# A change to a kernel

A Trainium2 kernel in raw Bass. Each change is traced through the code before it is run; then its result is given, and at the end why.

## The inputs

From the reference program:

~~~python
kernel_name = 'mk_vit_tower_d1_tok_img256_r4_a581df'
~~~

The reference program's inputs, by name, type and shape:

~~~text
x: float32 [16, 3, 224, 224]
L0_tok_W_embed: float32 [192, 64]
L0_tok_b_embed: float32 [64]
L0_tok_W_gcn: float32 [3, 64, 64]
L0_tok_b_gcn: float32 [3, 64]
L0_tok_W_out: float32 [64, 64]
L0_tok_b_out: float32 [64]
L0_tok_edge_index: int32 [2, 3024]
L0_attn_Win: float32 [64, 64]
L0_attn_bin_: float32 [64]
L0_attn_Wout: float32 [64, 64]
L0_attn_bout: float32 [64]
L0_attn_A: float32 [4, 64, 64]
L0_attn_Bm: float32 [4, 64, 64]
L0_attn_Cm: float32 [4, 64, 64]
L0_attn_Dm: float32 [4, 64, 64]
L0_ffn_attention_mask: float32 [8, 1, 1, 1024]
L0_ffn_wr: float32 [64, 1]
L0_ffn_br: float32 [1]
L0_ffn_w1: float32 [64, 256]
L0_ffn_b1: float32 [256]
L0_ffn_w2: float32 [256, 64]
L0_ffn_b2: float32 [64]
~~~

## The kernel

This version passes the check below. Parts that the changes do not touch are left out, as marked.

~~~python
from contextlib import ExitStack
import concourse.bass as bass
from concourse import mybir
F32 = mybir.dt.float32
BF16 = mybir.dt.bfloat16
I32 = mybir.dt.int32
ALU = mybir.AluOpType
ACT = mybir.ActivationFunctionType
AX = mybir.AxisListType
NB = 16
NP = NB // 2
HP = NP // 2
GRID = 28
N = GRID * GRID
TT = 112
NT = N // TT
HN = N // 2
CH = 64
LC = 28
NCH = N // LC
NG = 3
NL = 4
NE = 4 * GRID * (GRID - 1)
EC = 28
EP = NE // EC
ZW = 3 * LC + 4
QB = CH + 1
LEVELS = 5
KK = N // 2 - 1
UNITS = 2 * NT
EPS = 1e-5
RADIX = [29, 26, 23, 20, 17, 14, 11, 8, 5, 2, 0]
BW = TT + 2 * GRID
YB0 = 4
HALVES = 2 * NP
GH = GRID // 2
CHECK = 2
LATE = NP - 2
FIRST = 3
STEPS = 2 * NL
ORDER = {(4, 1): (5, 0), (5, 0): (4, 1)}
DVE_N = 5
def tower(nc, x, w_embed, b_embed, w_gcn, b_gcn, w_tok, b_tok, edges, w_in, b_in, w_out, b_out,
          A, B, C, D, wr, br, w1, b1, w2, b2,
          c_ident, c_tri, c_sum, c_pos, c_digit, c_edges, c_band, c_deg, out):
    ctx = ExitStack()
    with ctx:
        def sb(name, shape, dt=F32):
            return ctx.enter_context(nc.sbuf_tensor(name, shape, dt))
        def sem(name):
            return ctx.enter_context(nc.semaphore(name))
        PS = ctx.enter_context(nc.psum_tensor("PS", [128, 8, 512], F32))
        TOK = NT * NB * CH
        UC = sb("UC", [128, NP, N])
        UCF = UC[:, :, :].rearrange("p g n -> p (g n)")
        BIG = sb("BIG", [128, 2 * TOK])
        T = BIG[0:TT, 0:TOK].rearrange("p (k b c) -> p k b c", k=NT, b=NB)
        RES = BIG[0:TT, TOK:].rearrange("p (k b c) -> p k b c", k=NT, b=NB)
        HW = BIG[0:TT, 0:TOK].rearrange("p (k g m) -> p k g m", k=NT, g=NP)
        XP = BIG[0:84, 0:7168].rearrange("p (s g q) -> p s g q", s=4, g=GH)
        IOTA = BIG[:, 0:N]
        EF = BIG[0:EP, N:N + 2 * EC].rearrange("p (s j) -> p s j", s=2)
        CM = sb("CM", [128, NT * N])
        ADJ = CM[0:TT, :].rearrange("p (k n) -> p k n", k=NT)
        RW = CM[:, 0:LC * 128].rearrange("p (q n) -> p q n", q=LC)
        QC = (LC + 1) * QB
        Q = [BIG[0:CH, TOK + QC * l:TOK + QC * l + QC].rearrange("p (q c) -> p q c", c=QB) for l in range(NL - 1)]
        Q.append(CM[0:CH, 3328:3328 + QC].rearrange("p (q c) -> p q c", c=QB))
        r0 = TOK + 3 * QC
        PNN = BIG[0:CH, r0:r0 + 512].rearrange("p (l c) -> p l c", l=NL)
        tri_f = BIG[0:TT, r0 + 1024:r0 + 1024 + TT]
        EI = BIG[0:EP, r0 + 1136:r0 + 1192].bitcast(I32)
        EC_GRID = BIG[0:EP, r0 + 1192:r0 + 1248].bitcast(I32)
        PAR = CM[0:CH, 0:2048].rearrange("p (m l c) -> p m l c", m=4, l=NL)
        WIO = CM[0:CH, 2048:2304].rearrange("p (m c) -> p m c", m=2)
        PP = CM[0:CH, 2304:3328].rearrange("p (t k l c) -> p t k l c", t=2, k=2, l=NL)
        WOT = CM[0:CH, 3328 + QC:3328 + QC + 64]
        XS = sb("XS", [128, 2 * 2 * 1792])
        XIN = XS[0:84, :].rearrange("p (s w) -> p s w", s=2)
        AGG = XS[:, 0:2 * N].rearrange("p (s n) -> p s n", s=2)
        RZ = XS[:, 0:LC * ZW].rearrange("p (q z) -> p q z", q=LC)
        HID = XS[:, 0:8 * N].rearrange("p (s c n) -> p s c n", s=2, c=4)
        few = XS[0:TT, 8 * N:8 * N + TT].rearrange("p (k b) -> p k b", k=NT)
        XTB = sb("XTB", [128, 2 * 3 * HN])
        XT = XTB[:, :].rearrange("p (s c g i) -> p s c g i", s=2, c=3, g=GH)
        ONE = XTB[:, :].bitcast(BF16)
        EYEW = ONE[0:TT, 0:2 * N]
        OSRC = ONE[0:EP, 2 * N:4 * N].rearrange("p (s n) -> p s n", s=2)
        ODST = ONE[0:EP, 4 * N:4 * N + 2 * HN].rearrange("p (s n) -> p s n", s=2)
        DIAG = XTB[0:TT, 0:N].rearrange("p (k t) -> p k t", k=NT)
        GEL = XTB[0:TT, 0:1024].rearrange("p (s c) -> p s c", s=2)
        R = sb("R", [128, NL, LC, QB])
        RF = R[:, :, :, :].rearrange("p l q c -> p (l q c)")
        W1 = RF[:, 0:512].rearrange("p (q m) -> p q m", q=4)
        W2 = RF[:, 512:1024].rearrange("p (q m) -> p q m", q=4)
        WR = RF[:, 1024:2048].rearrange("p (g d b) -> p g d b", g=NP, d=8)
        SWS = sb("SWS", [128, NL, LEVELS, 128])
        SWD = sb("SWD", [128, NL, 2, CH])
        SWO = sb("SWO", [128, NL, 64])
        POS = sb("POS", [128, N])
        ST = POS[0:TT, 0:672].rearrange("p (h u s) -> p h u s", h=2, s=6)
        IDENT = sb("IDENT", [128, 128])
        II = sb("II", [64, 128])
        CEN = sb("CEN", [64, 128])
        TRI = sb("TRI", [TT, 2 * TT], BF16)
        SUMM = sb("SUMM", [128, 129])
        DIG = sb("DIG", [128, len(RADIX)], I32)
        ONES = sb("ONES", [128, 129])
        BAND = sb("BAND", [TT, BW])
        WE = sb("WE", [128, 3, 128])
        WG = sb("WG", [128, NG, 128])
        WL = sb("WL", [128, 3, 128])
        BIAS = sb("BIAS", [128, 10])
        BROW = sb("BROW", [TT, 5, CH])
        DG = sb("DG", [TT, 4, NT])
        DROW = sb("DROW", [128, N])
        NE_ = sb("NE_", [EP, 2])
        FLAG = sb("FLAG", [1, 1], I32)
        LNS = sb("LNS", [TT, 6, 56])
        MEAN = sb("MEAN", [TT, 2, 56])
        RSTD = sb("RSTD", [TT, 2, 56])
        SC = sb("SC", [128, 2, HP, LC + 1])
        SX = sb("SX", [128, HP, LC])
        ZS = sb("ZS", [64, 2, HP * LC])
        ZT = sb("ZT", [TT, 2, NT, 8])
        EJ = sb("EJ", [64, 4, TT])
        WROW = CM[:, 0:N]
        JUNK = CM[:, N:2 * N]
        GTR = CM[0:NB, 2 * N:3 * N]
        EQR = CM[0:NB, 3 * N:4 * N]
        KEY = sb("KEY", [128, 4], I32)
        CNT = sb("CNT", [128, 2])
        PREF = sb("PREF", [128, 2], I32)
        WTOK = sb("WTOK", [TT, NT, NB])
        GEB = sb("GEB", [TT, 2, NT, NB], BF16)
        GSUM = sb("GSUM", [TT, NB])
        GSB = sb("GSB", [TT, NB], BF16)
        WM = sb("WM", [TT, NT, NB])
        first_in = sem("first_in")
        emb_in = sem("emb_in")
        graph_in = sem("graph_in")
        par_in = sem("par_in")
        wts_in = sem("wts_in")
        late_in = sem("late_in")
        mlp_in = sem("mlp_in")
        wr_set = sem("wr_set")
        zeroed = sem("zeroed")
        x_in = [sem("x_in0"), sem("x_in1")]
        perm_a = sem("perm_a")
        perm_p = sem("perm_p")
        flag_mm = sem("flag_mm")
        flag_set = sem("flag_set")
        pre_mm = sem("pre_mm")
        pre_ev = sem("pre_ev")
        eye_set = sem("eye_set")
        hot = sem("hot")
# ... lines 157 to 159 left out
        dg_set = sem("dg_set")
# ... lines 161 to 166 left out
        emb_t = sem("emb_t")
        emb_tv = sem("emb_tv")
# ... lines 169 to 211 left out
        def bank():
            return PS[:, 4 + len(prep) % 4, :]
        def product(mms, copies, after):
            prep.append((mms, copies, after))
            return len(prep) - 1
        def level():
            level_end.append(len(prep))
            return len(prep) - 1
        def layers(ap):
            return ap.rearrange("p (l c) -> p l c", l=NL)
        def blocks(dst, src):
            return [(dst(slice(64 * a, 64 * a + 64), a), src(slice(64 * a, 64 * a + 64))) for a in range(2)]
        def build_prep():
# ... lines 225 to 240 left out
            while m < LC + 1:
# ... lines 242 to 256 left out
                if w <= 7:
                    level()
                last = len(prep) - 1
                turn = 1 - turn
                m *= 2
# ... lines 262 to 282 left out
                    c = bank()
                    o = c[:, 0:7 * QB].rearrange("p (q c) -> p q c", q=7)
                    product([(o, PAR[:, 1, l, :], Q[l][:, q:q + 7, :])], [(R[:, l, q:q + 7, :], o)], powers)
                last = level()
        build_prep()
        NPREP = len(prep)
        def prep_level(i):
            lo = level_end[i - 1] if 0 < i <= len(level_end) else 0
            if i >= len(level_end):
                return range(0)
            return range(lo, level_end[i])
        x_v = x.rearrange("b c (g i) w -> b (c g) (i w)", i=8)
        out_v = out.rearrange("b (k p) c -> p k b c", p=TT)
        halves = [slice(0, 64), slice(64, 128)]
        emb_loads = [(WE[s, :, s], w_embed.rearrange("(c q) m -> q c m", c=3)) for s in halves]
        emb_loads += [(BIAS[s, 0:1], b_embed.unsqueeze(1)) for s in halves] + [(POS[:, :], c_pos)]
        graph_loads = [
            (EI, edges.rearrange("s (p j) -> p s j", p=EP)), (EC_GRID, c_edges.rearrange("s (p j) -> p s j", p=EP)),
            (DG[:, 0, :], c_deg), (BAND[:, :], c_band),
        ]
        par_loads = [(PAR[:, m, :, 64 * a:64 * a + 64], w.rearrange("l n c -> n l c"))
                     for m, w, n in ((0, A, 1), (1, B, 2), (2, C, 1), (3, D, 2)) for a in range(n)]
        par_loads += [(WIO[:, j, 64 * a:64 * a + 64], w) for j, w in enumerate((w_in, w_out)) for a in range(2)]
        wts_loads = []
        for s in halves:
            wts_loads += [
                (WG[s, :, s], w_gcn.rearrange("l c m -> c l m")), (BIAS[s, 1:4], b_gcn.rearrange("l c -> c l")),
                (WL[s, 0, s], w_tok), (BIAS[s, 4:8], b1.rearrange("(q c) -> c q", c=64)), (BIAS[s, 9:10], wr),
            ]
        late_loads = [
            (tri_f, c_tri), (SUMM[:, :], c_sum), (DIG[:, :], c_digit),
            (BROW[:, 0, :], b_tok.partition_broadcast(TT)), (BROW[:, 1, :], b_in.partition_broadcast(TT)),
            (BROW[:, 2, :], b_out.partition_broadcast(TT)), (BROW[:, 3, :], b2.partition_broadcast(TT)),
            (BROW[:, 4, :], b2.partition_broadcast(TT)),
            (BIAS[:, 8:9], br.partition_broadcast(128)),
        ]
        def turned(r, h):
            if r < 2:
                return (2 * h + r) * NT
            q, h = ORDER.get((r - 1, h), (r - 1, h))
            return (q + 1) * UNITS + h * NT
        def normed(eng, q, h, k):
            q, h = ORDER.get((q, h), (q, h))
            if k < DVE_N:
                eng.wait_ge(t_ready, (2 * q + h) * DVE_N + k + 1)
            else:
                eng.wait_ge(t_ready_p, (2 * q + h) * (NT - DVE_N) + k - DVE_N + 1)
        ACT_E, POOL_E = [0, 1, 2], [3]
        def permuted(eng, e):
            n = e // 4
            if e % 4 in ACT_E:
                eng.wait_ge(perm_a, len(ACT_E) * n + ACT_E.index(e % 4) + 1)
            else:
                eng.wait_ge(perm_p, n + 1)
        def permute(eng, copy, e, done):
            g = e // 2
            eng.wait_ge(x_in[g % 2], 32 * (g // 2 + 1))
            if e >= 4:
                eng.wait_ge(emb_t, 3 * (e - 3))
            src = XIN[:, g % 2, :].rearrange("p (a g j) -> p g a j", a=16, g=GRID)
            copy(XP[:, e % 4, :, :].rearrange("p g (a j) -> p g a j", a=16),
                 src[:, GH * (e % 2):GH * (e % 2) + GH]).then_inc(done, 1)
        @block.sync
        def _(sp):
            def load_pair(g):
                for a in range(2):
                    sp.dma_start(XIN[:, g % 2, a * 1792:a * 1792 + 1792], x_v[2 * g + a]).then_inc(x_in[g % 2], 16)
            sp.dma_start(IDENT[:, :], c_ident).then_inc(first_in, 16)
            load_pair(0)
            sp.wait_ge(zeroed, 1)
            for dst, src in emb_loads:
                sp.dma_start(dst, src, allow_slow_non_contiguous=True).then_inc(emb_in, 16)
            for dst, src in par_loads[0:6]:
                sp.dma_start(dst, src).then_inc(par_in, 16)
            load_pair(1)
            for dst, src in par_loads[6:]:
                sp.dma_start(dst, src).then_inc(par_in, 16)
            for dst, src in graph_loads:
                sp.dma_start(dst, src).then_inc(graph_in, 16)
            sp.wait_ge(zeroed, 2)
            for dst, src in wts_loads:
                sp.dma_start(dst, src, allow_slow_non_contiguous=True).then_inc(wts_in, 16)
            for g in range(2, NP):
                permuted(sp, 2 * g - 4)
                permuted(sp, 2 * g - 3)
                load_pair(g)
            for l in range(NL):
                if l > 0:
                    sp.wait_ge(sconv_mm, 2 * l)
                else:
                    sp.wait_ge(zeroed, 3)
                    sp.wait_ge(pre_ev, NPREP)
                for a, s in enumerate(halves):
                    sp.dma_start(RW[s, :, 64 * a:64 * a + 64], R[s, l, :, 0:CH]).then_inc(taps_in, 16)
            sp.wait_ge(zeroed, 4)
            for s in halves:
                sp.dma_start(W1[s, :, s], w1.rearrange("c (q m) -> c q m", m=64)).then_inc(mlp_in, 16)
                sp.dma_start(W2[s, :, s], w2.rearrange("(q c) m -> c q m", c=64)).then_inc(mlp_in, 16)
            for g in range(LATE):
                sp.wait_ge(o_done, g + 1)
                for a in range(2):
                    sp.dma_start(out_v[:, :, 2 * g + a, :], T[:, :, 2 * g + a, :]).then_inc(stored, 16)
            for g in range(LATE, NP):
                for s in range(2):
                    sp.wait_ge(o_done, LATE + 2 * (g - LATE) + s + 1)
                    for a in range(2):
                        k = slice(4 * s, 4 if s == 0 else NT)
                        sp.dma_start(out_v[:, k, 2 * g + a, :], T[:, k, 2 * g + a, :]).then_inc(stored, 16)
            sp.wait_ge(stored, 16 * (NB + 2 * (NP - LATE)))
        @block.tensor
        def _(pe):
            mm = nc.tensor.matmul
            SXF = SX[:, :, :].rearrange("p g c -> p (g c)")
            def degree_rows(after):
                pe.wait_ge(dg_set, after)
                for k in range(NT):
                    last = mm(PS[:, 6 + k // 4, TT * (k % 4):TT * (k % 4) + TT], ONES[0:TT, 0:128], DIAG[:, k, :],
                              start=True, stop=True)
                last.then_inc(row_mm, 1)
            def grid_check(done):
                pe.wait_ge(pre_ev, done)
                pe.wait_ge(flag_mm, 1)
                mm(PS[0:1, 5, 0:1], ONES[0:EP, 0:1], NE_[:, 0:1], start=True, stop=True).then_inc(flag_mm, 1)
                degree_rows(1)
                pe.wait_ge(row_ev, 1)
                pe.wait_ge(flag_set, 1)
            def patches(e):
                permuted(pe, e)
                if e == 0:
                    pe.wait_ge(first_in, 16)
                for q in range(3):
                    if e > 0:
                        if q == 1:
                            pe.wait_ge(emb_tw, e)
                        else:
                            pe.wait_ge(emb_tv, 2 * e - 1 + q // 2)
                    for t in range(5 if q < 2 else 4):
                        last = nc.tensor.transpose(PS[:, q, 84 * t:84 * t + 84], XP[:, e % 4, 5 * q + t, :], IDENT[0:84, 0:84])
                    last.then_inc(emb_t, 1)
            def embed(e):
                pe.wait_ge(emb_tv, 2 * e + 2)
                pe.wait_ge(emb_tw, e + 1)
                if e > 0:
                    pe.wait_ge(emb_ev, e)
                for c in range(3):
                    last = mm(PS[:, 3, 0:HN], WE[:, c, :], XT[:, e % 2, c, :, :], start=(c == 0), stop=(c == 2))
                last.then_inc(emb_mm, 1)
            def prepare(i):
                for n in prep_level(i):
                    mms, _, after = prep[n]
                    need = max(after, n - 4)
                    if need >= 0:
                        pe.wait_ge(pre_ev, need + 1)
                    for o, lhsT, rhs in mms:
                        last = mm(o, lhsT, rhs, start=True, stop=True)
                    last.then_inc(pre_mm, 1)
            patches(0)
            pe.wait_ge(emb_in, 16 * len(emb_loads))
            for e in range(HALVES):
                if e + 1 < HALVES:
                    patches(e + 1)
                embed(e)
                if e == 0:
                    pe.wait_ge(par_in, 16 * len(par_loads))
                    pe.wait_ge(zeroed, 2)
                prepare(e)
                if e == CHECK:
                    grid_check(level_end[e])
            for i in range(HALVES, len(level_end)):
                prepare(i)
            pe.wait_ge(emb_ev, HALVES)
            pe.wait_ge(pre_ev, NPREP)
            pe.wait_ge(wts_in, 16 * len(wts_loads))
            pe.wait_ge(graph_in, 16 * len(graph_loads))
            other_graph = nc.tensor.value_load(FLAG[0:1, 0:1], min_val=0, max_val=2 * NE)
            with nc.tensor.If(other_graph > 0):
                pe.wait_ge(eye_set, 1)
                for s in range(2):
# ... lines 461 to 467 left out
                    with nc.tensor.Fori(0, EC // 2) as c:
                        for j in range(2):
                            pe.wait_ge(hot, c * 2 + (s * EC + j + 1))
                            for k in range(NT):
                                last = mm(PS[0:TT, k, 0:HN], OSRC[:, j, TT * k:TT * k + TT], ODST[:, j, :],
# ... lines 473 to 512 left out
            def token_major(n, h, k, w):
                for g in range(HP):
                    last = mm(PS[0:TT, n % 2, 128 * g:128 * g + 128], UC[:, HP * h + g, TT * k:TT * k + TT],
                              w, start=True, stop=True)
                last.then_inc(tok_mm, 1)
            def h1_units(h, k0, k1):
                for k in range(k0, k1):
                    n = h * UNITS + k
                    pe.wait_ge(h_ready, (NG - 1) * NP + HP * (h + 1))
                    if n >= 2:
                        pe.wait_ge(tok_ev, n - 1)
                    token_major(n, h, k, WL[:, 0, :])
            def last_aggregates(sparse):
                aggregate(NG - 1, sparse, 0, HP)
                for i in range(HP):
                    h1_units(0, 2 * i, min(2 * i + 2, NT))
                    aggregate(NG - 1, sparse, HP + i, HP + i + 1)
# ... lines 530 to 557 left out
            def win_units(h):
                for k in range(NT):
                    n = h * UNITS + NT + k
                    pe.wait_ge(uc_ready, turned(0, h) + k + 1)
                    pe.wait_ge(tok_ev, n - 1)
                    token_major(n, h, k, WL[:, 1, :])
            def mixer_input(h):
                transposes(0, h)
                win_units(h)
                transposes(1, h)
# ... lines 568 to 580 left out
            def output_taps(s, p0, p1):
                l, h = s // 2, s % 2
                for p in range(p0, min(p1, LC)):
                    if p == 0:
                        pe.wait_ge(toep, l + 1)
                        if s > 1:
                            pe.wait_ge(zt_ev, s - 1)
                    last = mm(PS[0:64, 4 + h, 0:TT], RZ[:, p, 0:64], UCF[:, HP * N * h + LC - 1 - p:HP * N * (h + 1):LC],
                              start=(p == 0), stop=(p == LC - 1))
                    if p == LC - 1:
                        last.then_inc(zconv_mm, 1)
            def scan(s, r):
                sh = 1 << (r - 1)
                pe.wait_ge(scan_ev, (LEVELS + 1) * s + r)
                o = PS[:, 6 + r % 2, 0:TT].rearrange("p (g c) -> p g c", g=HP)
                mm(o, IDENT[:, :], SC[:, (r - 1) % 2, :, 1:LC + 1], start=True, stop=True)
                mm(o[:, :, sh:LC], SWS[:, s // 2, r - 1, :], SC[:, (r - 1) % 2, :, 1:LC + 1 - sh],
                   start=False, stop=True, skip_group_check=True).then_inc(scan_mm, 1)
            def z_states(s):
                pe.wait_ge(scan_ev, (LEVELS + 1) * (s + 1))
                mm(PS[0:64, 4 + s % 2, 0:TT], SWO[:, s // 2, :], SXF, start=False, stop=True,
                   skip_group_check=True).then_inc(z_mm, 1)
            def z_tokens(s):
                pe.wait_ge(z_ev, s + 1)
                zv = ZS[:, :, :].rearrange("p a (g k c) -> p c k g a", g=HP, c=4)
                for c in range(4):
                    last = mm(PS[0:TT, 4 + s % 2, 128:128 + 8 * NT], EJ[:, c, :], zv[:, c], start=(c == 0), stop=(c == 3))
                last.then_inc(zt_mm, 1)
            def advance(s):
                for r in range(1, LEVELS + 1):
                    output_taps(s, 6 * r - 6, 6 * r)
                    scan(s, r)
                z_states(s)
                z_tokens(s)
            def direct(s, k):
                l, h = s // 2, s % 2
                n = 2 * UNITS + s * NT + k
                pe.wait_ge(tok_ev, n - 1)
                token_major(n, h, k, SWD[:, l, :, :])
            def project(h, k):
                w = h * NT + k
                pe.wait_ge(uc_ready, turned(5, h) + k + 1)
                if w >= 2:
                    pe.wait_ge(w_ev, w - 1)
                if h == 1:
                    pe.wait_ge(uc_ready, turned(5, h) + NT)
                for g in range(HP):
                    last = mm(PS[0:TT, 6 + w % 2, 128 * g:128 * g + 128], UC[:, HP * h + g, TT * k:TT * k + TT],
                              WL[:, 2, :], start=True, stop=True)
                last.then_inc(w_mm, 1)
# ... lines 631 to 649 left out
            def radix(r):
                pe.wait_ge(cnt_rd, r + 1)
                mm(PS[:, 7, 0:1], SUMM[:, 0:128], CNT[:, 1:2], start=True, stop=True).then_inc(rad_mm, 1)
            def masks():
                pe.wait_ge(msk_rd, 1)
# ... lines 655 to 666 left out
                mm(o, TRI[:, TT:2 * TT], GSB[:, :].unsqueeze(1).broadcast_to([TT, NT, NB]), start=False, stop=True,
                   skip_group_check=True).then_inc(msk_mm, 1)
            def up(g, q):
                for s in range(2):
                    n = 8 * g + 2 * q + s
                    if n >= 4:
                        pe.wait_ge(f_ev, n - 3)
                    else:
                        pe.wait_ge(tok_ev, 6 * UNITS)
                    mm(PS[:, n % 4, 0:HN], W1[:, q, :], UC[:, g, HN * s:HN * s + HN],
                       start=True, stop=True).then_inc(f_mm, 1)
            def down(g, s):
                n = 2 * g + s
                pe.wait_ge(f_ev, 8 * g + 8)
                if n >= 2:
                    pe.wait_ge(y_ev, n if g == LATE else n - 1)
                for k in range(4 * s, min(4 * s + 4, NT)):
                    for q in range(4):
                        last = mm(PS[0:TT, YB0 + s, 128 * (k - 4 * s):128 * (k - 4 * s) + 128],
                                  HID[:, g % 2, q, TT * k:TT * k + TT], W2[:, q, :], start=(q == 0), stop=(q == 3))
                last.then_inc(y_mm, 1)
            def pair(g, part):
                if part < 2:
                    up(g, 2 * part)
                    up(g, 2 * part + 1)
                else:
                    down(g, part - 2)
# ... lines 694 to 707 left out
                for g in range(NP):
                    last = mm(PS[:, 6 + s, 0:HN], WR[:, g, :, :].rearrange("p d b -> p (d b)"), UC[:, g, HN * s:HN * s + HN],
                              start=(g == 0), stop=(g == NP - 1))
            last.then_inc(r_mm, 1)
            r = 0
            for g in range(FIRST, NP):
                for part in range(4):
                    pair(g, part)
                    if r < len(RADIX):
                        radix(r)
                    elif r == len(RADIX):
                        masks()
                    r += 1
        @block.scalar
        def _(act):
            for e in range(-2, HALVES):
                if e + 2 < HALVES and (e + 2) % 4 in ACT_E:
                    permute(act, nc.scalar.copy, e + 2, perm_a)
                if e < 0:
                    continue
                if e >= 2:
                    act.wait_ge(emb_mm, e - 1)
                for q in (0, 2):
                    act.wait_ge(emb_t, 3 * e + q + 1)
                    n = 5 if q < 2 else 4
                    nc.scalar.copy(XT[:, e % 2, :, 5 * q:5 * q + n, :],
                                   PS[:, q, 0:84 * n].rearrange("p (g c i) -> p c g i", g=n, c=3)).then_inc(emb_tv, 1)
            act.wait_ge(wts_in, 16 * len(wts_loads))
            for l in range(NG):
                for g in range(NP):
                    n = l * NP + g
                    act.wait_ge(agg_sc, n + 1)
                    nc.scalar.activation(UC[:, g, :], AGG[:, n % 2, :], ACT.Relu,
                                         bias=BIAS[:, 1 + l:2 + l]).then_inc(h_ready, 1)
            def to_uc(r, h, k0=0, k1=NT):
                for k in range(k0, k1):
                    n = turned(r, h) + k
                    act.wait_ge(tp_mm, n + 1)
                    nc.scalar.copy(UC[:, HP * h:HP * h + HP, TT * k:TT * k + TT],
                                   PS[:, (6 if r >= 5 and h == 1 else 2) + n % 2, 0:HP * TT].rearrange("p (g t) -> p g t", g=HP))\
                        .then_inc(uc_ready, 1)
            to_uc(0, 0)
            to_uc(1, 0)
            def scan(s, r):
                if r == 0:
                    act.wait_ge(sconv_mm, s + 1)
                else:
                    act.wait_ge(scan_mm, LEVELS * s + r)
                src = PS[:, 6 + r % 2, 0:TT].rearrange("p (g c) -> p g c", g=HP)
                if r < LEVELS:
                    nc.scalar.copy(SC[:, r % 2, :, 1:LC + 1], src).then_inc(scan_ev, 1)
                else:
                    nc.scalar.copy(SX[:, :, 1:LC], src[:, :, 0:LC - 1]).then_inc(scan_ev, 1)
            def z_out(s):
                act.wait_ge(z_mm, s + 1)
                for a in range(2):
                    rows = slice(32 * a, 32 * a + 32)
                    ins = nc.scalar.copy(ZS[rows, a, :], PS[rows, 4 + s % 2, 0:TT])
                ins.then_inc(z_ev, 1)
            def z_tokens(s):
                act.wait_ge(zt_mm, s + 1)
                if s > 1:
                    act.wait_ge(tok_ev, 2 * UNITS + (s - 1) * NT)
                nc.scalar.copy(ZT[:, s % 2, :, :].rearrange("p k b -> p (k b)"),
                               PS[0:TT, 4 + s % 2, 128:128 + 8 * NT]).then_inc(zt_ev, 1)
            def advance(s):
                for r in range(LEVELS + 1):
                    scan(s, r)
                z_out(s)
                z_tokens(s)
            def gelu(s, k):
                n = 2 * UNITS + s * NT + k
                u = s * NT + k
                act.wait_ge(tok_mm, n + 1)
                if u >= 2:
                    act.wait_ge(gel_used, u - 1)
                for b in range(8):
                    ins = nc.scalar.activation(GEL[:, n % 2, CH * b:CH * b + CH], PS[0:TT, n % 2, CH * b:CH * b + CH],
                                               ACT.Gelu, bias=ZT[:, s % 2, k, b:b + 1])
                ins.then_inc(tok_ev, 1)
            act.wait_ge(zeroed, 3)
            advance(0)
            to_uc(0, 1)
            to_uc(1, 1)
            for s in range(STEPS):
                act.wait_ge(zt_ev, s + 1)
                for k in range(NT):
                    gelu(s, k)
                    if s > 0 and k < 3:
                        to_uc((s - 1) // 2 + 2, (s - 1) % 2, (0, 2, 5)[k], (2, 5, NT)[k])
                if s + 1 < STEPS:
                    advance(s + 1)
            def mlp_gelu(g):
                if g >= 2:
                    act.wait_ge(y_mm, 2 * g - 2)
                for q in range(4):
                    for s in range(2):
                        n = 8 * g + 2 * q + s
                        act.wait_ge(f_mm, n + 1)
                        nc.scalar.activation(HID[:, g % 2, q, HN * s:HN * s + HN], PS[:, n % 4, 0:HN],
                                             ACT.Gelu_apprx_tanh, bias=BIAS[:, 4 + q:5 + q]).then_inc(f_ev, 1)
            def y_out(g, s):
                nk, k0 = (4 if s == 0 else 3), 4 * s
                act.wait_ge(y_mm, 2 * g + s + 1)
                if s == 0:
                    act.wait_ge(res_b, 3 + g // HP)
                nc.scalar.copy(T[:, k0:k0 + nk, 2 * g:2 * g + 2, :].rearrange("p k a c -> p k (a c)"),
                               PS[0:TT, YB0 + s, 0:128 * nk].rearrange("p (k m) -> p k m", k=nk)).then_inc(y_ev, 1)
            to_uc(6, 0)
# ... lines 817 to 822 left out
                    y_out(g, 1)
                if g == 0:
                    to_uc(5, 1)
        @block.gpsimd
        def _(pool):
            chain = [0]
            def link(ins):
                chain[0] += 1
                ins.then_inc(pool_ch, 1)
                pool.wait_ge(pool_ch, chain[0])
            g_ = nc.gpsimd
            g_.memset(WE[:, :, :], 0.0)
            g_.memset(BIAS[:, :], 0.0).then_inc(zeroed, 1)
            g_.memset(ONES[:, 0:128], 1.0)
            g_.memset(ONES[:, 128:129], 1.0 / CH)
            pool.wait_ge(first_in, 16)
            g_.tensor_copy(II[:, 0:64], IDENT[0:64, 0:64])
            g_.tensor_copy(II[:, 64:128], IDENT[0:64, 0:64])
            for a in range(2):
                g_.tensor_scalar(CEN[:, 64 * a:64 * a + 64], IDENT[0:64, 0:64], -1.0 / CH, None, ALU.add)
            for l in range(NL):
                g_.tensor_copy(Q[l][:, 0, 0:CH], IDENT[0:64, 0:64])
            g_.memset(WG[:, :, :], 0.0)
            g_.memset(WL[:, :, :], 0.0)
            g_.memset(SWD[:, :, :, :], 0.0)
            g_.memset(SWO[:, :, :], 0.0)
            link(g_.memset(SWS[:, :, :, :], 0.0))
            g_.memset(TRI[:, TT:2 * TT], 1.0).then_inc(zeroed, 1)
            pool.wait_ge(zeroed, 2)
            for dst, src in late_loads:
                pool.dma_start(dst, src).then_inc(late_in, 16)
            def mixer_tables():
                g_.memset(SX[:, :, :], 0.0)
                link(g_.memset(SC[:, :, :, :], 0.0))
                g_.memset(ZS[:, :, :], 0.0)
                link(g_.memset(EJ[:, :, :], 0.0))
                for a in range(2):
                    rows = slice(32 * a, 32 * a + LC)
                    link(g_.tensor_copy(EJ[rows, :, :].rearrange("p c (d j) -> p (c d) j", j=LC)[:, 0:16:5, :],
                                        IDENT[rows, rows].unsqueeze(1).broadcast_to([LC, 4, LC])))
            for e in range(HALVES):
                if e % 4 in POOL_E:
                    permute(pool, g_.tensor_copy, e, perm_p)
                if e == 3:
                    pool.wait_ge(perm_p, 1)
                    mixer_tables()
                    pool.wait_ge(late_in, 16 * len(late_loads))
                    link(g_.tensor_copy(TRI[:, 0:TT], tri_f))
            pool.wait_ge(flag_set, 1)
            other_graph = nc.gpsimd.value_load(FLAG[0:1, 0:1], min_val=0, max_val=2 * NE)
            pool.wait_ge(perm_p, HALVES // 4)
            pool.wait_ge(emb_mm, HALVES)
            with nc.gpsimd.If(other_graph > 0):
                g_.memset(EYEW[:, :], 0.0).then_inc(pool_gen, 1)
                pool.wait_ge(pool_gen, 1)
                g_.affine_select(out=EYEW[:, :], in_=EYEW[:, :], compare_op=ALU.not_equal, fill=1.0, base=N,
                                 pattern=[[-1, 2 * N]], channel_multiplier=1).then_inc(pool_gen, 1)
                pool.wait_ge(pool_gen, 2)
                g_.iota(IOTA[:, :], pattern=[[1, N]], base=0, channel_multiplier=0,
                        allow_small_or_imprecise_dtypes=True).then_inc(eye_set, 1)
                pool.wait_ge(eye_set, 1)
            pool.wait_ge(agg_mm, NG * NP)
            pool.wait_ge(h_ready, NG * NP)
            link(g_.memset(RZ[:, :, :], 0.0))
            g_.memset(RW[:, :, :], 0.0).then_inc(zeroed, 1)
            pool.wait_ge(zeroed, 3)
            def norm(q, h, src):
                place = ORDER.get((q, h), (q, h))
                pool.wait_ge(mean_set, 2 * place[0] + place[1] + 1)
                for k in range(DVE_N, NT):
                    t = T[:, k, 8 * h:8 * h + 8, :]
                    mean, rstd = (v[:, h, 8 * k:8 * k + 8].unsqueeze(2).broadcast_to([TT, 8, CH]) for v in (MEAN, RSTD))
                    link(g_.tensor_tensor(t, src[:, k, 8 * h:8 * h + 8, :], mean, ALU.subtract))
                    g_.tensor_tensor(t, t, rstd, ALU.mult).then_inc(t_ready_p, 1)
            for h in range(2):
                norm(0, h, RES)
                pool.wait_ge(t_ready, (h + 1) * DVE_N)
                rv = RES[:, :, 8 * h:8 * h + 8, :]
                for k in range(NT):
                    ins = g_.tensor_tensor(rv[:, k], rv[:, k], BROW[:, 2, :].unsqueeze(1).broadcast_to([TT, 8, CH]), ALU.add)
                ins.then_inc(res_b, 1)
            def mlp_room():
                pool.wait_ge(taps_in, 32 * NL)
                pool.wait_ge(toep, NL)
                link(g_.memset(RF[:, 0:1024], 0.0))
                g_.memset(RF[:, 1024:2048], 0.0).then_inc(zeroed, 1)
                pool.wait_ge(zeroed, 4)
                for a, s in enumerate(halves):
                    flat = RF[s, 1024:2048]
# ... lines 912 to 914 left out
                g_.memset(GSUM[:, :], 0.0).then_inc(wr_set, 1)
                pool.wait_ge(wr_set, 1)
            def last_norm(h):
                norm(5, h, RES)
                for k in (DVE_N - 1, NT - 1):
                    normed(pool, 5, h, k)
                for k in range(NT):
                    rv = RES[:, k, 8 * h:8 * h + 8, :]
                    ins = g_.tensor_tensor(rv, rv, T[:, k, 8 * h:8 * h + 8, :], ALU.add)
                ins.then_inc(res_b, 1)
            def b2_added(g):
                pool.wait_ge(y_ev, 2 * g + 2)
                t = T[:, :, 2 * g:2 * g + 2, :].rearrange("p k a c -> p k (a c)")
                row = BROW[:, 3:5, :].rearrange("p a c -> p (a c)").unsqueeze(1).broadcast_to([TT, NT, 2 * CH])
                g_.tensor_tensor(t, t, row, ALU.add).then_inc(y_b, 1)
            for s in range(STEPS):
# ... lines 931 to 933 left out
                for k in range(NT):
                    u = s * NT + k
                    pool.wait_ge(tok_ev, 2 * UNITS + u + 1)
                    tv = T[:, k, 8 * h:8 * h + 8, :]
                    g_.tensor_tensor(tv, tv, GEL[:, u % 2, :].rearrange("p (b c) -> p b c", b=8),
# ... lines 939 to 947 left out
        def _(dve):
            chain = [0]
            v_ = nc.vector
            def link(ins):
                chain[0] += 1
                ins.then_inc(dve_ch, 1)
                dve.wait_ge(dve_ch, chain[0])
            def rsqrt(v, y, t, link=link):
                link(v_.tensor_scalar(t.bitcast(I32), v.bitcast(I32), 1, None, ALU.logical_shift_right))
                link(v_.tensor_scalar(y.bitcast(I32), t.bitcast(I32), -1.0, float(0x5f3759df), ALU.mult, ALU.add))
                for _ in range(3):
                    link(v_.scalar_tensor_tensor(out=t, in0=y, scalar=-0.5, in1=y, op0=ALU.mult, op1=ALU.mult))
                    link(v_.tensor_tensor(t, t, v, ALU.mult))
                    link(v_.scalar_tensor_tensor(out=y, in0=t, scalar=1.5, in1=y, op0=ALU.add, op1=ALU.mult))
            def degree_diagonal(link):
                rsqrt(DG[:, 0, :], DG[:, 1, :], DG[:, 2, :], link)
                for k in range(NT):
                    ins = v_.tensor_scalar(DIAG[:, k, :], IDENT[0:TT, 0:TT], DG[:, 1, k:k + 1], None, ALU.mult)
                ins.then_inc(dg_set, 1)
            def degree_rows(n):
                dve.wait_ge(row_mm, n)
                v_.tensor_copy(DROW[:, 0:4 * TT], PS[:, 6, 0:4 * TT])
                v_.tensor_copy(DROW[:, 4 * TT:N], PS[:, 7, 0:3 * TT]).then_inc(row_ev, 1)
            def grid_edges():
                dve.wait_ge(graph_in, 16 * len(graph_loads))
                link(v_.tensor_tensor(EC_GRID.bitcast(F32), EI, EC_GRID, ALU.not_equal))
                v_.tensor_reduce(NE_[:, 0:1], EC_GRID.bitcast(F32), AX.X, ALU.add).then_inc(flag_mm, 1)
                degree_diagonal(link)
            def grid_check():
                dve.wait_ge(flag_mm, 2)
                v_.tensor_copy(FLAG[:, :], PS[0:1, 5, 0:1]).then_inc(flag_set, 1)
                degree_rows(1)
            dve.wait_ge(first_in, 16)
            def group(e):
                if e >= 2:
                    dve.wait_ge(emb_mm, e - 1)
                dve.wait_ge(emb_t, 3 * e + 2)
                v_.tensor_copy(XT[:, e % 2, :, 5:10, :],
                               PS[:, 1, 0:420].rearrange("p (g c i) -> p c g i", g=5, c=3)).then_inc(emb_tw, 1)
            def embedded(e):
                dve.wait_ge(emb_mm, e + 1)
                cols = slice(GH * (e % 2), GH * (e % 2) + GH)
                v_.scalar_tensor_tensor(out=UC[:, e // 2, :].rearrange("p (i g) -> p g i", i=GRID)[:, cols, :],
                                        in0=PS[:, 3, 0:HN].rearrange("p (g i) -> p g i", g=GH), scalar=BIAS[:, 0:1],
                                        in1=POS[:, :].rearrange("p (i g) -> p g i", i=GRID)[:, cols, :],
                                        op0=ALU.add, op1=ALU.add).then_inc(emb_ev, 1)
            def prepare(i):
                for n in prep_level(i):
                    dve.wait_ge(pre_mm, n + 1)
                    for dst, src in prep[n][1]:
                        ins = v_.tensor_copy(dst, src)
                    ins.then_inc(pre_ev, 1)
            group(0)
            dve.wait_ge(emb_in, 16 * len(emb_loads))
            for e in range(HALVES):
                if e + 1 < HALVES:
                    group(e + 1)
                embedded(e)
                if e == CHECK:
                    grid_edges()
                prepare(e)
                if e == CHECK:
                    grid_check()
            for i in range(HALVES, len(level_end)):
                prepare(i)
            dve.wait_ge(pre_ev, NPREP)
            other_graph = nc.vector.value_load(FLAG[0:1, 0:1], min_val=0, max_val=2 * NE)
            with nc.vector.If(other_graph > 0):
                general = [0]
                def glink(ins):
                    general[0] += 1
                    ins.then_inc(dve_gen, 1)
                    dve.wait_ge(dve_gen, general[0])
                dve.wait_ge(eye_set, 1)
                glink(v_.tensor_copy(EF, EI.rearrange("p (s j) -> p s j", s=2)))
                for s in range(2):
                    with nc.vector.Fori(0, EC // 2) as c:
                        for j in range(2):
                            dve.wait_ge(hot_mm, c * 2 + (s * EC + j + 1))
                            v_.tensor_scalar(OSRC[:, j, :], IOTA[0:EP, :], EF[:, 0, bass.ds(c * 2 + j, 1)], None, ALU.is_equal)
                            v_.tensor_scalar(ODST[:, j, :], IOTA[0:EP, HN * s:HN * s + HN], EF[:, 1, bass.ds(c * 2 + j, 1)],
                                             None, ALU.is_equal).then_inc(hot, 1)
                    dve.wait_ge(hot_mm, (s + 1) * EC + 2)
                    for k in range(NT):
                        v_.tensor_copy(ADJ[:, k, HN * s:HN * s + HN], PS[0:TT, k, 0:HN]).then_inc(adj_ev, 1)
                dve.wait_ge(deg_mm, 1)
                glink(v_.tensor_copy(DG[:, 0, :], PS[0:TT, 0, 0:NT]))
                degree_diagonal(glink)
                degree_rows(2)
            def scale(l, g):
                n = l * NP + g
                dve.wait_ge(agg_mm, n + 1)
                if n >= 2:
                    dve.wait_ge(h_ready, n - 1)
                b0 = 4 + 2 * (n % 2)
                v_.tensor_tensor(AGG[:, n % 2, :].rearrange("p (s j) -> p s j", s=2), PS[:, b0:b0 + 2, 0:HN],
                                 DROW[:, :].rearrange("p (s j) -> p s j", s=2), ALU.mult).then_inc(agg_sc, 1)
            for l in range(NG):
                for h in range(2):
                    for k in range(NT):
# ... lines 1048 to 1051 left out
                        v_.tensor_scalar(HW[:, k, HP * h:HP * h + HP, :].rearrange("p g m -> p (g m)"), PS[0:TT, n % 2, :],
                                         DG[:, 1, k:k + 1], None, ALU.mult).then_inc(hw_ev, 1)
                for g in range(NP if l + 1 < NG else HP):
                    scale(l, g)
            def statistics(q, h, src, k):
                if k == 0 and q > 0:
                    normed(dve, q - 1, h, NT - 1)
                for b in range(8):
                    ins = v_.bn_stats(ST[:, h, 8 * k + b, :], src[:, k, 8 * h + b, :])
                if k + 1 == NT:
                    link(ins)
            def norm(q, h, src, ready=None, twice=False):
                if ready:
                    for k in range(NT):
# ... lines 1066 to 1088 left out
                for k in range(DVE_N + 1):
                    if k < DVE_N:
                        chain[0] += 1
                        v_.tensor_tensor(t[:, k], src[:, k, 8 * h:8 * h + 8, :], mean[:, k], ALU.subtract).then_inc(dve_ch, 1)
                    if k > 0:
                        dve.wait_ge(dve_ch, chain[0] - (k < DVE_N))
                        v_.tensor_tensor(t[:, k - 1], t[:, k - 1], rstd[:, k - 1], ALU.mult).then_inc(t_ready, 1)
            def row(j):
                return BROW[:, j, :].unsqueeze(1).broadcast_to([TT, 8, CH])
            def from_psum(n, h, k, dst, other):
                dve.wait_ge(tok_mm, n + 1)
                v_.tensor_tensor(dst[:, k, 8 * h:8 * h + 8, :], PS[0:TT, n % 2, :].rearrange("p (b c) -> p b c", b=8),
                                 other, ALU.add).then_inc(tok_ev, 1)
            def h1_unit(h, k):
                n = h * UNITS + k
                from_psum(n, h, k, RES, row(0))
                dve.wait_ge(tok_ev, n + 1)
                statistics(0, h, RES, k)
            def toeplitz(l):
                for a, s in enumerate(halves):
                    flat = RZ[s, :, :].rearrange("p q z -> p (q z)")
                    diag = bass.AP(tensor=flat.tensor, offset=flat.offset + LC + 32 * a,
                                   ap=[list(flat.ap[0]), [ZW - 1, LC], [1, LC]])
                    link(v_.tensor_copy(diag, R[s, l, :, CH].unsqueeze(1).broadcast_to([64, LC, LC])))
                v_.memset(RZ[halves[1], :, 60:64], 0.0)
                v_.memset(RZ[halves[0], :, LC:60], 0.0).then_inc(toep, 1)
            dve.wait_ge(late_in, 16 * len(late_loads))
            for i in range(HP):
                for k in range(2 * i, min(2 * i + 2, NT)):
# ... lines 1118 to 1129 left out
            def last_norm(h):
                dve.wait_ge(res_b, h + 1)
                for k in range(NT):
                    w = h * NT + k
                    dve.wait_ge(w_mm, w + 1)
                    rv = RES[:, k, 8 * h:8 * h + 8, :]
                    v_.tensor_tensor(rv, PS[0:TT, 6 + w % 2, :].rearrange("p (b c) -> p b c", b=8), rv, ALU.add).then_inc(w_ev, 1)
                    dve.wait_ge(w_ev, w + 1)
                    statistics(5, h, RES, k)
                norm(5, h, RES)
# ... lines 1140 to 1147 left out
            def threshold(key):
                link(v_.tensor_scalar(KEY[:, 1:2], key, 31, -1, ALU.arith_shift_right, ALU.bitwise_xor))
                link(v_.tensor_scalar(KEY[:, 2:3], KEY[:, 1:2], -2147483648, None, ALU.bitwise_or))
                link(v_.tensor_tensor(KEY[:, 3:4], KEY[:, 2:3], key, ALU.bitwise_xor))
            def radix(r):
                sh = RADIX[r]
                tail = r == len(RADIX) - 1
                link(v_.tensor_tensor(KEY[:, 0:1], PREF[:, 0:1], DIG[:, r:r + 1], ALU.bitwise_or))
                threshold(KEY[:, 0:1])
                link(v_.tensor_scalar(JUNK, WROW, KEY[:, 3:4].bitcast(F32), 0.0, ALU.is_ge, ALU.add, accum_out=CNT[:, 0:1]))
                v_.tensor_scalar(CNT[:, 1:2], CNT[:, 0:1], SUMM[:, 128:129], 0.5 if tail else 1.0, ALU.is_ge,
                                 ALU.mult).then_inc(cnt_rd, 1)
            def digit(r):
                dve.wait_ge(rad_mm, r + 1)
                link(v_.tensor_scalar(PREF[:, 1:2], PS[:, 7, 0:1], -1.0, None, ALU.add))
                if RADIX[r]:
                    link(v_.tensor_scalar(PREF[:, 1:2], PREF[:, 1:2], RADIX[r], None, ALU.logical_shift_left))
                link(v_.tensor_tensor(PREF[:, 0:1], PREF[:, 0:1], PREF[:, 1:2], ALU.bitwise_or))
            def mask_rows():
                threshold(PREF[:, 0:1])
                thr = KEY[0:NB, 3:4].bitcast(F32)
                v_.tensor_scalar(GTR, WROW[0:NB, :], thr, None, ALU.is_gt)
                v_.tensor_scalar(EQR, WROW[0:NB, :], thr, None, ALU.is_equal).then_inc(msk_rd, 1)
# ... lines 1171 to 1182 left out
            def finish(g, k0=0, k1=NT):
                t = T[:, k0:k1, 2 * g:2 * g + 2, :]
                w = WM[:, k0:k1, 2 * g:2 * g + 2].unsqueeze(3).broadcast_to([TT, k1 - k0, 2, CH])
                link(v_.tensor_tensor(t, t, w, ALU.mult))
                v_.tensor_tensor(t, t, RES[:, k0:k1, 2 * g:2 * g + 2, :], ALU.add).then_inc(o_done, 1)
            def y_out(g, s):
                k0, k1 = (0, 4) if s == 0 else (4, NT)
                dve.wait_ge(y_mm, 2 * g + s + 1)
                dve.wait_ge(res_b, 4)
                row = BROW[:, 3:5, :].rearrange("p a c -> p (a c)").unsqueeze(1).broadcast_to([TT, k1 - k0, 2 * CH])
                v_.tensor_tensor(T[:, k0:k1, 2 * g:2 * g + 2, :].rearrange("p k a c -> p k (a c)"),
                                 PS[0:TT, YB0 + s, 0:128 * (k1 - k0)].rearrange("p (k m) -> p k m", m=128),
                                 row, ALU.add).then_inc(y_ev, 1)
                dve.wait_ge(y_ev, 2 * g + s + 1)
# ... lines 1197 to 1211 left out
_INS = ["x", "L0_tok_W_embed", "L0_tok_b_embed", "L0_tok_W_gcn", "L0_tok_b_gcn", "L0_tok_W_out", "L0_tok_b_out",
# ... lines 1213 to 1252 left out
def kernel(**inputs):
# ... lines 1254 to 1259 left out
    for name, value in given:
        a = np.ascontiguousarray(value)
        arrays[f"in_{name}"] = a
        args.append(nc.dram_tensor(f"in_{name}", a.shape, mybir.dt.from_np(a.dtype), kind="ExternalInput").ap())
    out = nc.dram_tensor("out_0", (NB, N, CH), F32, kind="ExternalOutput").ap()
# ... lines 1265 to 1268 left out
~~~

## The check

Each version is built for the chip and then run in the instruction-level simulator with its race detector on. The run must end, and the outputs must be finite and agree with the reference within bounds. A version can fail by a data race, a semaphore race, a deadlock, NaN or inf, wrong values, a read of memory that it has not written, or a refusal by the build. The simulator fills memory that was never written with NaN and refuses most reads of bytes that still belong to an earlier tile.

## Change 1, to the kernel above

~~~diff
--- before.py
+++ after.py
@@ -34,7 +34,7 @@
 YB0 = 4
 HALVES = 2 * NP
 GH = GRID // 2
-CHECK = 2
+CHECK = 3
 LATE = NP - 2
 FIRST = 3
 STEPS = 2 * NL
@@ -138,6 +138,7 @@
         WM = sb("WM", [TT, NT, NB])
         first_in = sem("first_in")
         emb_in = sem("emb_in")
+        pos_in = sem("pos_in")
         graph_in = sem("graph_in")
         par_in = sem("par_in")
         wts_in = sem("wts_in")
@@ -295,7 +296,7 @@
         out_v = out.rearrange("b (k p) c -> p k b c", p=TT)
         halves = [slice(0, 64), slice(64, 128)]
         emb_loads = [(WE[s, :, s], w_embed.rearrange("(c q) m -> q c m", c=3)) for s in halves]
-        emb_loads += [(BIAS[s, 0:1], b_embed.unsqueeze(1)) for s in halves] + [(POS[:, :], c_pos)]
+        pos_loads = [(BIAS[s, 0:1], b_embed.unsqueeze(1)) for s in halves] + [(POS[:, :], c_pos)]
         graph_loads = [
             (EI, edges.rearrange("s (p j) -> p s j", p=EP)), (EC_GRID, c_edges.rearrange("s (p j) -> p s j", p=EP)),
             (DG[:, 0, :], c_deg), (BAND[:, :], c_band),
@@ -352,11 +353,11 @@
             sp.wait_ge(zeroed, 1)
             for dst, src in emb_loads:
                 sp.dma_start(dst, src, allow_slow_non_contiguous=True).then_inc(emb_in, 16)
-            for dst, src in par_loads[0:6]:
+            for dst, src in pos_loads:
+                sp.dma_start(dst, src, allow_slow_non_contiguous=True).then_inc(pos_in, 16)
+            for dst, src in par_loads:
                 sp.dma_start(dst, src).then_inc(par_in, 16)
             load_pair(1)
-            for dst, src in par_loads[6:]:
-                sp.dma_start(dst, src).then_inc(par_in, 16)
             for dst, src in graph_loads:
                 sp.dma_start(dst, src).then_inc(graph_in, 16)
             sp.wait_ge(zeroed, 2)
@@ -998,12 +999,12 @@
                         ins = v_.tensor_copy(dst, src)
                     ins.then_inc(pre_ev, 1)
             group(0)
-            dve.wait_ge(emb_in, 16 * len(emb_loads))
+            dve.wait_ge(pos_in, 16 * len(pos_loads))
             for e in range(HALVES):
                 if e + 1 < HALVES:
                     group(e + 1)
                 embedded(e)
-                if e == CHECK:
+                if e == CHECK - 1:
                     grid_edges()
                 prepare(e)
                 if e == CHECK:
~~~

### Trace

1. The diff, in order.
   - `CHECK` goes from 2 to 3. It moves PE's `grid_check` (PSUM banks 5, 6, 7) and the DVE's `grid_check`.
   - A new semaphore `pos_in` is added.
   - `emb_loads` keeps the two `WE` loads. `pos_loads` takes the two `BIAS[s, 0:1]` loads and `POS`.
   - SP issues `pos_loads` on `pos_in`, then all of `par_loads`, then `load_pair(1)`.
   - The DVE waits for `pos_in` instead of `emb_in`.
   - The DVE calls `grid_edges` at `e == CHECK - 1`, which is 2, and `grid_check` at 3.

2. Split loads: does every reader still wait? PE waits `emb_in` for `16 * len(emb_loads)`, now 32, and `embed` reads only `WE` and `XT`. The DVE waits `pos_in` at 48 before `embedded(0)`, which reads `BIAS[:, 0:1]` and `POS`. Both lists are issued after `sp.wait_ge(zeroed, 1)`, which follows the memsets of `WE` and `BIAS`. Both waits ask for the full total, so no partial count is trusted. The other `BIAS` columns are covered by `wts_in` and `late_in`. Closed by `dve.wait_ge(pos_in, 16 * len(pos_loads))`.

3. Reordered parameter loads: PE waits `par_in` at the full `16 * len(par_loads)`, and the targets `PAR` and `WIO` lie in `CM[0:CH, 0:2304]`. Pool's early write to `Q[3]` starts at column 3328. `load_pair(1)` fills `XIN` slot 1, which nothing has used yet, and `permute` waits `x_in[1]` at 32. The move changes timing only.

4. Flag handshake: `grid_edges` at e=2 makes `flag_mm` 1. PE's `grid_check` at e=3 waits for 1, and its matmul makes it 2. The DVE waits for 2 after `prepare(3)`, then sets `flag_set`. PE waits for `pre_ev` at `level_end[3]`, and the DVE supplies that in `prepare(3)` before its `grid_check`. No cycle shows. The number of levels is fixed in `build_prep`, partly left out, so the value of `level_end[3]` cannot be formed. On PSUM, that wait has all products through that level evacuated before banks 5, 6 and 7 are written, and `row_ev` and `flag_set` then hold PE until the DVE has read them.

5. What lives between `grid_edges` at e=2 and `grid_check` at e=3? `NE_` is a buffer of its own. `DG` is too. `DIAG` is not: `DIAG = XTB[0:TT, 0:N]` is columns 0 to 783. `XT` views the same `XTB` as `s c g i`, so slot 0 is columns 0 to 1175 and slot 1 is 1176 to 2351. `DIAG` therefore lies in `XT` slot 0, which even values of e use.

6. Order before the change, around e=2. On the DVE: `group(3)` (slot 1), `embedded(2)` after `emb_mm` 3 (slot 0 has been read), then `DIAG` is written. On PE: `patches(3)`, `embed(2)`, `prepare(2)`, `grid_check`, and only then `patches(4)`. The slot's next writers wait on `emb_t` from `patches(4)`, so `DIAG` is free of intruders until PE has consumed it.

7. Order after the change. PE: `patches(3)`, `embed(2)`, `prepare(2)`, then at e=3 `patches(4)`, `embed(3)`, `prepare(3)`, `grid_check`. Now `patches(4)` raises `emb_t` to 13, 14 and 15 before `degree_rows` reads `DIAG`. Does something hold the writers of slot 0 back?
   - ACT at e=4: `act.wait_ge(emb_mm, e - 1)` is 3, met by `embed(2)`. `act.wait_ge(emb_t, 3 * e + q + 1)` is 13 for q=0 and 15 for q=2, met by `patches(4)`. Its preceding `permute` for 6 waits `x_in` and `emb_t` 9, unrelated to the check.
   - ACT then writes `XT[:, 0, :, 0:5, :]`: columns 0–139, 392–531 and 784–923. With q=2 it writes g 10 to 13: columns 280–391, 672–783 and more. Both overlap `DIAG` on partitions 0 to 111.

8. Could PE's read be ordered after ACT's copies? `grid_check` waits `pre_ev`, `flag_mm` and `dg_set`, all raised by the DVE. On that path the DVE passed `group(4)`, which needs `emb_t` 14, and `embedded(3)`, which needs `emb_mm` 4. `patches(4)` itself waits only `emb_tv` 7 and 8 and `emb_tw` 4, all from e=3. `embed(3)` asks `emb_tv` 8. None comes from ACT's copies at e=4; those raise `emb_tv` to 9 and 10, first awaited by `patches(5)` and `embed(4)`, behind the check. In the other direction, ACT waits for nothing raised by `grid_check`. The read of `DIAG` and the writes of `XT` slot 0 are unordered. The Trainium skill's architecture page says engines run in parallel and synchronise only through semaphores, and that unsynchronised access to the same memory is a real hazard.

9. ACT's writes against the DVE's writes of `DIAG`: PE may hold `patches(4)` until part of the DVE's `prepare(2)` is done, depending on level 2's products, whose sizes are not printed. That pair is left undecided; step 8 does not depend on it.

10. Values: the DVE itself runs `group(4)` at e=3, after `grid_edges`, writing g 5 to 9: columns 140–279 and 532–671. PE's `pre_ev` wait for `level_end[3]` comes after that write, since `prepare(3)` follows `group(4)` in the DVE's order. So `DIAG` is spoiled there on every schedule and `DROW` gets image data, which `scale` multiplies into every layer. The numbers would be wrong too, but an outcome comparison comes after the run, while the unordered accesses of step 8 are met during it.

11. Weighing: the load split closes. The delayed check leaves `DIAG` in `XT` slot 0 while ACT fills that slot for e=4, with no wait in either direction between that copy and PE's `degree_rows`. With the race detector on, a data race is forecast as the first failure; wrong values rank behind it.

Verdict before the run: it fails with a data race (chance of passing: 3 in 100).

### Result

The version failed with a data race.

~~~text
RaceCondition: Single-core race (core 0)
READ(XTB) without proper synchronization with prior op WRITE(XTB) which is Activation instruction #15, but this READ is only synchronized with Activation instructions through #13.
Prior Instruction I-4072 : ACT TensorCopy wait:S[emb_t]>=13 out=[dt.float32@XTB_set:[[2352, 128], [392, 3], [1, 140]]] in=[dt.float32@PS_set:[[4096, 128], [28, 3], [84, 5], [1, 28]]]  update:S[emb_tv]++1
Current Instruction I-348 :  PE Matmult wait:S[dg_set]>=1 out=[dt.float32@PS_set+3072:[[4096, 128], [1, 112]]] in=[dt.float32@XTB_set:[[2352, 112], [1, 112]], dt.float32@ONES_set:[[129, 112], [1, 128]]] start_tensor_calc=True stop_tensor_calc=True tile_size=(128, 128) tile_position=(0, 0) 
~~~

## Trying a fix

Steps 7 and 8 found this: ACT's `emb_t>=13` copy is the e=4, q=0 write, and PE's `dg_set>=1` matmul reads `DIAG` first. `CHECK = 3` needs `DIAG` in slot 1, written after `embedded(3)`; edge comparison can stay at e=2.

~~~diff
--- before.py
+++ after.py
@@ -88,5 +88,5 @@
         OSRC = ONE[0:EP, 2 * N:4 * N].rearrange("p (s n) -> p s n", s=2)
         ODST = ONE[0:EP, 4 * N:4 * N + 2 * HN].rearrange("p (s n) -> p s n", s=2)
-        DIAG = XTB[0:TT, 0:N].rearrange("p (k t) -> p k t", k=NT)
+        DIAG = XTB[0:TT, 3 * HN:3 * HN + N].rearrange("p (k t) -> p k t", k=NT)
         GEL = XTB[0:TT, 0:1024].rearrange("p (s c) -> p s c", s=2)
         R = sb("R", [128, NL, LC, QB])
@@ -974,5 +974,4 @@
                 link(v_.tensor_tensor(EC_GRID.bitcast(F32), EI, EC_GRID, ALU.not_equal))
                 v_.tensor_reduce(NE_[:, 0:1], EC_GRID.bitcast(F32), AX.X, ALU.add).then_inc(flag_mm, 1)
-                degree_diagonal(link)
             def grid_check():
                 dve.wait_ge(flag_mm, 2)
@@ -1007,4 +1006,6 @@
                 if e == CHECK - 1:
                     grid_edges()
+                if e == CHECK:
+                    degree_diagonal(link)
                 prepare(e)
                 if e == CHECK:
~~~

`embedded(3)` waits `emb_mm` 4, so slot 1 is read before `DIAG` fills columns 1176 to 1959. ACT next writes slot 1 at `emb_t` 16, raised by `patches(5)` behind PE's check; the DVE's `group(5)` follows `row_mm`. No semaphore count changes. In the general branch `DIAG` now overlaps `OSRC` and `ODST`, likely finished at `deg_mm`. A second fault hidden in left-out preparation lines remains the main risk. Chance of passing: 90 in 100.

The patched version passed the check.

The run bears out the forecast: the patch cures the race, since every later writer of slot 1 now waits behind PE's reads. It was not run on a chip. If the cause's "reads `DIAG` first" is taken as before ACT's copy, it is wrong: the message lists ACT's copy as the prior operation, and nothing orders the two. `CHECK = 3` does not strictly need slot 1 either; slot 1 is one place that no engine overwrites in that span. The patch gives up the early `degree_diagonal`, now at e=3. The general branch's overlap is judged partly from left-out lines, and the output shown does not say whether the run took that branch.

## Why change 1 failed

The deciding rule is in the code, where no wait ran in either direction, and in the architecture page, which calls unsynchronised access to the same memory a real hazard. In the kernel above, `grid_check` stood before `patches(4)`, so PE raised `emb_t` to 13 only after its reads of `DIAG`; that program order protected them. A chip could be harmed: `DROW` could be built from image data (not run).

The trace in hindsight. Steps 5 to 8 decided it. Step 8 is false in "`patches(4)` itself waits only `emb_tv` 7 and 8 and `emb_tw` 4": `permuted(pe, 4)` also waits `perm_a` 4. That is ACT's #8, before its e=2 copies, so the finding stands. Step 10's "on every schedule" rests on level 3 holding a product, which `build_prep`, partly left out, does not show; its wrong values were not seen in a run. The patched version lacks that second fault: `group(4)` still writes slot 0, but `DIAG` is in slot 1. Step 9's doubt about the DVE's writes of `DIAG` rested on level 2's unprinted products; in the patched version those writes follow `embedded(3)`, and ACT's next writes to slot 1 wait for `patches(5)`.

To carry over. When a read of a buffer that shares memory with another buffer is moved later, list the next writers of that memory on every engine, the one that filled the buffer included, and check that each is still ordered after the completion of that read.
